# A change to a kernel

A Trainium2 kernel in raw Bass for eight cores. Each change is traced through the code before it is run; then its result is given, and at the end why.

## The inputs

From the reference program:

~~~python
kernel_name = 'mk_recurrent_d1_jaxref_1024_8783a4'
~~~

The reference program's inputs, by name, type and shape, before any split over the cores:

~~~text
L0_attn_x: float32 [8, 4096, 1024]
L0_attn_decay_logit: float32 [1024]
L0_attn_W: float32 [1024, 1024]
L0_attn_b: float32 [1024]
L0_attn_conv_w: float32 [1024, 1, 5]
L0_attn_conv_b: float32 [1024]
L0_ffn_cn_w1: float32 [1024, 1024]
L0_ffn_cn_b1: float32 [1024]
L0_ffn_cn_w2: float32 [1024, 512]
L0_ffn_cn_b2: float32 [512]
L0_ffn_cn_w3: float32 [512, 256]
L0_ffn_cn_b3: float32 [256]
L0_ffn_cn_w4: float32 [256, 1]
L0_ffn_cn_b4: float32 [1]
L0_ffn_gc_w1: float32 [1024, 512]
L0_ffn_gc_b1: float32 [512]
L0_ffn_gc_w2: float32 [512, 256]
L0_ffn_gc_b2: float32 [256]
L0_ffn_gc_w3: float32 [256, 1]
L0_ffn_gc_b3: float32 [1]
L0_ffn_adaptive_range: float32 [1]
~~~

## The kernel

This version passes the check below.

~~~python
import numpy as np
from contextlib import ExitStack
import concourse.bass as bass
import concourse.mybir as mybir
from concourse.bass_utils import run_bass_kernel_spmd
F32 = mybir.dt.float32
BF16 = mybir.dt.bfloat16
AF = mybir.ActivationFunctionType
ALU = mybir.AluOpType
AX = mybir.AxisListType
P = 128
D = 1024
NCH = D // P
T = 4096
TT = 256
NT = T // TT
NB = T // P
EPS = 1e-5
N_CORES = 8
GROUPS = [(0,), (1,), (2, 3), (4, 5), (6, 7), (8, 9), (10, 11), (12, 13), (14,), (15,)]
def group_of(i):
    return [i in g for g in GROUPS].index(True)
SV_DL = 0
SV_BATT = 8
SV_CONVB = 16
SV_B1 = 24
SV_B2 = 32
SV_B3 = 36
SV_GB1 = 38
SV_GB2 = 42
SV_CW = 44
SV_W4 = 84
SV_G3 = 86
SV = 88
def build_nc():
    nc = bass.Bass("TRN2", target_bir_lowering=False)
    xt = nc.dram_tensor("x_t", [NT, P, NCH * TT], F32, kind="ExternalInput").ap()
    xr_h = nc.dram_tensor("x_n", [NT, P, 2 * D], F32, kind="ExternalInput").ap()
    wts_h = nc.dram_tensor("w_ret_t", [4, P, 2 * D], F32, kind="ExternalInput").ap()
    w1_h = nc.dram_tensor("cn_w1", [P, NCH, D], F32, kind="ExternalInput").ap()
    w2_h = nc.dram_tensor("cn_w2", [P, NCH, 512], F32, kind="ExternalInput").ap()
    w3_h = nc.dram_tensor("cn_w3", [P, 4, 256], F32, kind="ExternalInput").ap()
    g1_h = nc.dram_tensor("gc_w1", [P, NCH, 512], F32, kind="ExternalInput").ap()
    g2_h = nc.dram_tensor("gc_w2", [P, 4, 256], F32, kind="ExternalInput").ap()
    sv_h = nc.dram_tensor("svec", [P, SV], F32, kind="ExternalInput").ap()
    sr_h = nc.dram_tensor("srow", [1, 4], F32, kind="ExternalInput").ap()
    yt = nc.dram_tensor("y_t", [NT, P, NCH * TT], F32, kind="ExternalOutput").ap()
    scr = nc.dram_tensor("scr_stats", [NB * 2 * P], F32, kind="Internal").ap()
    uses = [0] * 8
    slot = {}
    held = [None] * 8
    def place(key, bank):
        slot[key] = (bank, uses[bank], held[bank])
        uses[bank] += 1
        held[bank] = key
    held[6] = ("z", 0)
    held[7] = ("z", 1)
    place(("mr", 0), 4)
    place(("mr", 1), 5)
    for j in range(4):
        place(("u", 0, j), (2 * j) % 6)
        place(("v", 0, j), (2 * j + 1) % 6)
    place(("l2", 0, 0, 0), 2)
    place(("l2", 0, 0, 1), 3)
    place(("l3", 0, 0), 4)
    place(("l4", 0, 0), 5)
    for d in range(4):
        place(("a", 0, d), d)
    place("gz", 4)
    place("g1", 5)
    place("g2", 6)
    place("g3", 7)
    for k in range(NT):
        if k > 0:
            place(("a", k, 0), 0)
            place(("a", k, 1), 1)
            place(("a", k, 2), 5)
            place(("a", k, 3), 6)
        place(("l2", k, 1, 0), 2)
        place(("l2", k, 1, 1), 3)
        place(("l3", k, 1), 4)
        place(("l4", k, 1), 7)
        if k + 1 < NT:
            for j in range(4):
                place(("u", k + 1, j), 2 * j)
                place(("v", k + 1, j), 2 * j + 1)
        place(("l2", k, 2, 0), 0)
        place(("l2", k, 2, 1), 1)
        if k + 1 < NT:
            place(("l2", k + 1, 0, 0), 2)
            place(("l2", k + 1, 0, 1), 3)
        place(("l3", k, 2), 4)
        if k + 1 < NT:
            place(("l3", k + 1, 0), 5)
        place(("l4", k, 2), 6)
        if k + 1 < NT:
            place(("l4", k + 1, 0), 7)
    with ExitStack() as ctx:
        e_ = ctx.enter_context
        def sb(name, shape, dt):
            return e_(nc.sbuf_tensor(name, shape, dt))
        def sem(name):
            return e_(nc.semaphore(name))
        wtsb = sb("wtsb", [P, NCH, D], BF16)
        w1b = sb("w1b", [P, NCH, D], BF16)
        w1n = sb("w1n", [P, 4, D], BF16)
        w2b = sb("w2b", [P, NCH, 512], BF16)
        w3b = sb("w3b", [P, 4, 256], BF16)
        w4b = sb("w4b", [P, 2, P], BF16)
        gw2b = sb("gw2b", [P, 4, 256], BF16)
        gw3b = sb("gw3b", [P, 2, P], BF16)
        diag = sb("diag", [P, 40, P], BF16)
        svec = sb("svec_s", [P, SV], F32)
        srb = sb("srb", [P, 4], F32)
        a_t = sb("a_t", [P, NCH], F32)
        a_s = sb("a_s", [P, NCH], F32)
        oma = sb("oma", [P, NCH], F32)
        bsum = sb("bsum", [P, NCH], F32)
        half_b = sb("half_b", [P, 2], F32)
        c0col = sb("c0col", [P, 1], F32)
        c1col = sb("c1col", [P, 1], F32)
        tgf = sb("tgf", [P, 2], F32)
        carry = sb("carry", [P, NCH], F32)
        ones_f = sb("ones_f", [P, P], F32)
        gcvb = sb("gcvb", [P, NCH], BF16)
        gch1b = sb("gch1b", [P, 4], BF16)
        gch2b = sb("gch2b", [P, 2], BF16)
        bnst = sb("bnst", [P, 4, 2, 6], F32)
        sd = sb("sd", [P, NB], F32)
        stat = sb("stat", [P, NB, 2], F32)
        mrT = [sb(f"mrT{i}", [P, 32], F32) for i in range(2)]
        rm = sb("rm", [P, NB], F32)
        rmsum = sb("rmsum", [P, 1], F32)
        MR = sb("MR", [P, 512], F32)
        xn = [sb(f"xn{i}", [P, NCH * TT], F32) for i in range(3)]
        xnb = [sb(f"xnb{i}", [P, NCH, TT + 4], BF16) for i in range(2)]
        scanb = sb("scanb", [P, NCH, TT], F32)
        svb = sb("svb", [P, NCH, TT], BF16)
        Us = sb("Us", [P, NCH, TT], F32)
        Vs = sb("Vs", [P, NCH, TT], F32)
        h1 = [sb(f"h1_{i}", [P, NCH, TT], BF16) for i in range(2)]
        h2 = [sb(f"h2_{i}", [P, 4, TT], BF16) for i in range(2)]
        h3 = [sb(f"h3_{i}", [P, 2, TT], BF16) for i in range(2)]
        pre = sb("pre", [P, 4, 2, TT], F32)
        tk = [sb(f"tk{i}", [P, TT], F32) for i in range(3)]
        kt = [sb(f"kt{i}", [P, TT], F32) for i in range(2)]
        al2 = sb("al2", [P, TT], F32)
        be2 = sb("be2", [P, TT], F32)
        al3 = sb("al3", [P, TT], F32)
        be3 = sb("be3", [P, TT], F32)
        sv_ = [sb(f"sret{i}", [P, NCH * TT], F32) for i in range(2)]
        Zb = sb("Zb", [P, NCH * TT], F32)
        Gb = sb("Gb", [P, NCH * TT], F32)
        xr = [sb(f"xr{i}", [P, NCH * TT], F32) for i in range(2)]
        pb = [e_(nc.psum_tensor(f"pb{i}", [P, 512], F32)) for i in range(8)]
        gw1b = pre[:].rearrange("p a b t -> p (a b t)").bitcast(BF16).rearrange("p (c m) -> p c m", c=NCH)
        ring = [xr[0], xr[1], Zb, Gb, xn[2]]
        z_row = scanb[0:1].rearrange("p c t -> p (c t)")
        spread = scanb[:].rearrange("p c t -> p (c t)")
        ident = Us[:, 0, 0:P]
        def ct(t):
            return t[:].rearrange("p (c t) -> p c t", c=NCH)
        def bl(t):
            return t[:].rearrange("p (b f) -> p b f", b=2)
        s_small = sem("s_small")
        s_w1 = sem("s_w1")
        s_w2 = sem("s_w2")
        s_w3 = sem("s_w3")
        s_g1 = sem("s_g1")
        s_g2 = sem("s_g2")
        s_wst = [sem(f"s_wst{i}") for i in range(2)]
        s_rl = [sem(f"s_rl{i}") for i in range(5)]
        s_x = [sem(f"s_x{i}") for i in range(3)]
        s_mr = sem("s_mr")
        s_scr = sem("s_scr")
        s_xr = [sem(f"s_xr{i}") for i in range(2)]
        s_out = [sem(f"s_out{i}") for i in range(2)]
        s_full = [sem(f"s_full{i}") for i in range(8)]
        s_at = sem("s_at")
        s_set = sem("s_set")
        s_diag = sem("s_diag")
        s_wc = sem("s_wc")
        s_w1n = sem("s_w1n")
        s_id = sem("s_id")
        s_ag = sem("s_ag")
        s_ve = sem("s_ve")
        s_sq = sem("s_sq")
        s_r = sem("s_r")
        s_mrT = sem("s_mrT")
        s_spread = sem("s_spread")
        s_z = sem("s_z")
        s_bn = sem("s_bn")
        s_gd = sem("s_gd")
        s_ga = sem("s_ga")
        s_ln1 = sem("s_ln1")
        s_xn = sem("s_xn")
        s_cast = sem("s_cast")
        s_halo = sem("s_halo")
        s_scan = sem("s_scan")
        s_car = sem("s_car")
        s_sv = sem("s_sv")
        s_ku = sem("s_ku")
        s_uv = sem("s_uv")
        s_h1 = [sem(f"s_h1_{i}") for i in range(3)]
        s_h2 = [sem(f"s_h2_{i}") for i in range(3)]
        s_h3 = [sem(f"s_h3_{i}") for i in range(3)]
        s_tk = [sem(f"s_tk{i}") for i in range(3)]
        s_kd = sem("s_kd")
        s_pm = sem("s_pm")
        s_pre = sem("s_pre")
        s_ev = sem("s_ev")
        s_zm = sem("s_zm")
        s_out3 = sem("s_out3")
        s_tg = sem("s_tg")
        s_f2 = sem("s_f2")
        s_fin = sem("s_fin")
        block = e_(nc.Block())
        def emptied(key):
            if key == "gz":
                return s_gd, 2
            if key in ("g1", "g2", "g3"):
                return s_ga, int(key[1])
            kind, k = key[0], key[1]
            if kind == "z":
                return s_gd, 1
            if kind == "mr":
                return s_xn, k + 1
            if kind == "u":
                return s_ku, 4 * k + key[2] + 1
            if kind == "v":
                return s_uv, 4 * k + key[2] + 1
            if kind == "l2":
                return s_h2[key[2]], 4 * k + 2 * key[3] + 2
            if kind == "l3":
                return s_h3[key[2]], 2 * k + 2
            if kind == "l4":
                return s_tk[key[2]], k + 1
            return s_ev, 4 * k + key[2] + 1
        @block.sync
        def _(sync):
            sync.dma_start(out=svec[:], in_=sv_h).then_inc(s_small, 16)
            sync.dma_start(out=srb[:], in_=sr_h.broadcast_to([P, 4])).then_inc(s_small, 16)
            def ring_load(i):
                if i >= 5:
                    sync.wait_ge(s_z, i - 4)
                sync.dma_start(out=ring[i % 5][:], in_=xr_h[i]).then_inc(s_rl[i % 5], 16)
            def x_load(k):
                sync.dma_start(out=xn[k % 3][:], in_=xt[k]).then_inc(s_x[k % 3], 16)
            def w_load(i):
                if i >= 2:
                    sync.wait_ge(s_wc, i - 1)
                sync.dma_start(out=sv_[i % 2][:], in_=wts_h[i]).then_inc(s_wst[i % 2], 16)
            def mr_load(k):
                if k >= 3:
                    sync.wait_ge(s_xn, k)
                sync.wait_ge(s_scr, 128)
                sync.dma_start(out=MR[:], in_=scr[k * 512:(k + 1) * 512].partition_broadcast(P)).then_inc(s_mr, 16)
            ring_load(0)
            x_load(0)
            ring_load(1)
            ring_load(2)
            x_load(1)
            ring_load(3)
            ring_load(4)
            w_load(0)
            w_load(1)
            for i in range(5, 10):
                ring_load(i)
            w_load(2)
            ring_load(10)
            ring_load(11)
            w_load(3)
            for i in range(12, NT):
                ring_load(i)
            for h in range(2):
                sync.wait_ge(s_mrT, h + 1)
                dst = scr[h * 4096:(h + 1) * 4096].rearrange("(j i q) -> i j q", i=4, q=32)
                for i in range(4):
                    sync.dma_start(out=dst[i], in_=mrT[h][32 * i:32 * i + 32, :]).then_inc(s_scr, 16)
            for k in range(NT + 1):
                if k + 2 < NT:
                    if k == 0:
                        sync.wait_ge(s_z, 15)
                    else:
                        sync.wait_ge(s_out3, k)
                    x_load(k + 2)
                    mr_load(k + 2)
                if k < NT:
                    if k < 2:
                        sync.wait_ge(s_z, NT)
                    else:
                        sync.wait_ge(s_out[k % 2], 16 * (k // 2))
                    sync.dma_start(out=xr[k % 2][:], in_=xt[k]).then_inc(s_xr[k % 2], 16)
                if k >= 1:
                    sync.wait_ge(s_fin, k)
                    sync.dma_start(out=yt[k - 1], in_=xr[(k - 1) % 2][:]).then_inc(s_out[(k - 1) % 2], 16)
            sync.wait_ge(s_out[0], 16 * (NT // 2))
            sync.wait_ge(s_out[1], 16 * (NT // 2))
        @block.gpsimd
        def _(pool):
            pool.dma_start(out=w1b[:], in_=w1_h).then_inc(s_w1, 16)
            pool.memset(ident, 1.0).then_inc(s_id, 1)
            pool.wait_ge(s_id, 1)
            pool.affine_select(out=ident, in_=ident, pattern=[[1, P]], compare_op=ALU.is_equal, fill=0.0,
                               base=0, channel_multiplier=-1).then_inc(s_id, 1)
            pool.wait_ge(s_small, 32)
            for i in range(40):
                d = pool.affine_select(
                    out=diag[:, i, :],
                    in_=svec[:, SV_CW + i:SV_CW + i + 1].broadcast_to([P, P]),
                    pattern=[[1, P]], compare_op=ALU.is_equal, fill=0.0,
                    base=0, channel_multiplier=-1)
            d.then_inc(s_diag, 1)
            def halo(k):
                if k + 1 < NT:
                    pool.wait_ge(s_xn, k + 2)
                    pool.tensor_copy(out=xnb[k % 2][:, :, TT + 2:TT + 4], in_=ct(xn[(k + 1) % 3])[:, :, 0:2])
                    if k >= 1:
                        pool.wait_ge(s_ev, 4 * k)
                    pool.tensor_copy(out=xnb[(k + 1) % 2][:, :, 0:2],
                                     in_=ct(xn[k % 3])[:, :, TT - 2:TT]).then_inc(s_halo, 1)
                else:
                    pool.wait_ge(s_ev, 4 * (k - 1))
                    pool.memset(xnb[k % 2][:, :, TT + 2:TT + 4], 0.0).then_inc(s_halo, 1)
            pool.memset(xnb[0][:, :, 0:2], 0.0)
            pool.wait_ge(s_r, 2)
            pool.dma_start(out=w2b[:], in_=w2_h).then_inc(s_w2, 16)
            pool.dma_start(out=w3b[:], in_=w3_h).then_inc(s_w3, 16)
            halo(0)
            pool.wait_ge(s_r, 4)
            pool.dma_start(out=gw1b, in_=g1_h).then_inc(s_g1, 16)
            pool.dma_start(out=gw2b[:], in_=g2_h).then_inc(s_g2, 16)
            for k in range(1, NT):
                halo(k)
        @block.scalar
        def _(act):
            act.wait_ge(s_small, 32)
            act.activation(out=a_t[:], in_=svec[:, SV_DL:SV_DL + 8], func=AF.Tanh, scale=0.5).then_inc(s_at, 1)
            def filled(key):
                b, before, _ = slot[key]
                act.wait_ge(s_full[b], before + 1)
                return pb[b]
            def root(g):
                a, b = 2 * GROUPS[g][0], 2 * GROUPS[g][-1] + 2
                act.wait_ge(s_ve, g + 1)
                act.activation(out=sd[:, a:b], in_=sd[:, a:b], func=AF.Sqrt).then_inc(s_sq, 1)
            def cast_x(k):
                act.wait_ge(s_xn, k + 1)
                act.activation(out=xnb[k % 2][:, :, 2:TT + 2], in_=ct(xn[k % 3]), func=AF.Copy).then_inc(s_cast, 1)
            def cast_scan(k):
                act.wait_ge(s_scan, k + 1)
                act.activation(out=svb[:], in_=scanb[:], func=AF.Copy).then_inc(s_sv, 1)
            def gelu_u(k, j):
                bank = filled(("u", k, j))
                for m in (0, 1):
                    act.activation(out=h1[1][:, 2 * j + m, :], in_=bank[:, m * TT:(m + 1) * TT], func=AF.Gelu,
                                   bias=svec[:, SV_B1 + 2 * j + m:SV_B1 + 2 * j + m + 1]).then_inc(s_h1[0], 1)
            def keep_uv(k, j):
                bank = filled(("u", k, j))
                if k >= 1:
                    act.wait_ge(s_pre, 8 * (k - 1) + 4 + j + 1)
                act.activation(out=Us[:, 2 * j:2 * j + 2, :], in_=bank[:].rearrange("p (c t) -> p c t", c=2),
                               func=AF.Copy).then_inc(s_ku, 1)
                bank = filled(("v", k, j))
                act.activation(out=Vs[:, 2 * j:2 * j + 2, :], in_=bank[:].rearrange("p (c t) -> p c t", c=2),
                               func=AF.Copy).then_inc(s_uv, 1)
            def gelu_pre(k, c, j):
                n = 8 * k + 4 * (c - 1) + j
                act.wait_ge(s_pre, n + 1)
                for m in (0, 1):
                    act.activation(out=h1[0][:, 2 * j + m, :], in_=pre[:, n % 4, m, :], func=AF.Gelu,
                                   bias=svec[:, SV_B1 + 2 * j + m:SV_B1 + 2 * j + m + 1]).then_inc(s_h1[c], 1)
            def gelu2(k, c, d):
                bank = filled(("l2", k, c, d))
                for m in (0, 1):
                    e = 2 * d + m
                    act.activation(out=h2[c == 0][:, e, :], in_=bank[:, m * TT:(m + 1) * TT], func=AF.Gelu,
                                   bias=svec[:, SV_B2 + e:SV_B2 + e + 1]).then_inc(s_h2[c], 1)
            def gelu3(k, c):
                bank = filled(("l3", k, c))
                for m in (0, 1):
                    act.activation(out=h3[c == 0][:, m, :], in_=bank[:, m * TT:(m + 1) * TT], func=AF.Gelu,
                                   bias=svec[:, SV_B3 + m:SV_B3 + m + 1]).then_inc(s_h3[c], 1)
            def tanh_k(k, c):
                bank = filled(("l4", k, c))
                act.activation(out=tk[c][:], in_=bank[:, 0:TT], func=AF.Tanh, scale=0.5,
                               bias=half_b[:, 0:1]).then_inc(s_tk[c], 1)
            def evict(k, d):
                bank = filled(("a", k, d))
                if d == 0 and k >= 2:
                    act.wait_ge(s_fin, k - 1)
                for m in (0, 1):
                    e = 2 * d + m
                    a = act.activation(out=ct(sv_[k % 2])[:, e, :], in_=bank[:, m * TT:(m + 1) * TT],
                                       func=AF.Identity, bias=bsum[:, e:e + 1])
                a.then_inc(s_ev, 1)
            def tanh_out(k):
                act.wait_ge(s_out3, k + 1)
                if k >= 1:
                    act.wait_ge(s_fin, k)
                act.activation(out=Gb[:], in_=Zb[:], func=AF.Silu).then_inc(s_tg, 1)
            act.wait_ge(s_set, 1)
            root(0)
            root(1)
            cast_x(0)
            root(2)
            for j in range(4):
                gelu_u(0, j)
                keep_uv(0, j)
                if j == 1:
                    root(3)
            root(4)
            cast_x(1)
            cast_scan(0)
            gelu2(0, 0, 0)
            gelu2(0, 0, 1)
            gelu3(0, 0)
            tanh_k(0, 0)
            for g in range(5, 10):
                root(g)
            evict(0, 0)
            evict(0, 1)
            bank = filled("g1")
            for m in range(4):
                a = act.activation(out=gch1b[:, m:m + 1], in_=bank[:, m:m + 1], func=AF.Gelu,
                                   bias=svec[:, SV_GB1 + m:SV_GB1 + m + 1])
            a.then_inc(s_ga, 1)
            evict(0, 2)
            bank = filled("g2")
            for m in range(2):
                a = act.activation(out=gch2b[:, m:m + 1], in_=bank[:, m:m + 1], func=AF.Gelu,
                                   bias=svec[:, SV_GB2 + m:SV_GB2 + m + 1])
            a.then_inc(s_ga, 1)
            evict(0, 3)
            bank = filled("g3")
            act.activation(out=tgf[:, 0:1], in_=bank[:, 0:1], func=AF.Tanh, scale=0.5,
                           bias=half_b[:, 1:2]).then_inc(s_ga, 1)
            for k in range(NT):
                gelu_pre(k, 1, 0)
                if k >= 1:
                    evict(k, 0)
                gelu_pre(k, 1, 1)
                if k >= 1:
                    evict(k, 1)
                gelu_pre(k, 1, 2)
                gelu_pre(k, 1, 3)
                if k >= 1:
                    evict(k, 2)
                    if k + 1 < NT:
                        cast_x(k + 1)
                gelu2(k, 1, 0)
                gelu2(k, 1, 1)
                gelu3(k, 1)
                if k >= 1:
                    evict(k, 3)
                tanh_k(k, 1)
                if k >= 1:
                    tanh_out(k - 1)
                for j in range(4):
                    if k + 1 < NT:
                        gelu_u(k + 1, j)
                    gelu_pre(k, 2, j)
                    if k + 1 < NT:
                        keep_uv(k + 1, j)
                if k + 1 < NT:
                    cast_scan(k + 1)
                gelu2(k, 2, 0)
                gelu2(k, 2, 1)
                if k + 1 < NT:
                    gelu2(k + 1, 0, 0)
                    gelu2(k + 1, 0, 1)
                gelu3(k, 2)
                if k + 1 < NT:
                    gelu3(k + 1, 0)
                tanh_k(k, 2)
                if k + 1 < NT:
                    tanh_k(k + 1, 0)
            tanh_out(NT - 1)
        @block.vector
        def _(dve):
            dve.wait_ge(s_at, 1)
            dve.tensor_scalar(out=a_s[:], in0=a_t[:], scalar1=0.5, scalar2=0.5, op0=ALU.mult, op1=ALU.add)
            dve.tensor_scalar(out=oma[:], in0=a_t[:], scalar1=-0.5, scalar2=0.5, op0=ALU.mult, op1=ALU.add)
            dve.wait_ge(s_small, 32)
            dve.scalar_tensor_tensor(out=bsum[:], in0=svec[:, SV_BATT:SV_BATT + 8], scalar=1.0,
                                     in1=svec[:, SV_CONVB:SV_CONVB + 8], op0=ALU.mult, op1=ALU.add)
            dve.tensor_scalar(out=half_b[:], in0=srb[:, 0:2], scalar1=0.5, scalar2=None, op0=ALU.mult)
            for cc in range(2):
                dve.tensor_copy(out=w4b[:, cc, :], in_=svec[:, SV_W4 + cc:SV_W4 + cc + 1].broadcast_to([P, P]))
                dve.tensor_copy(out=gw3b[:, cc, :], in_=svec[:, SV_G3 + cc:SV_G3 + cc + 1].broadcast_to([P, P]))
            dve.memset(ones_f[:], 1.0)
            dve.memset(carry[:], 0.0).then_inc(s_set, 1)
            dve.wait_ge(s_set, 1)
            def stats(g):
                for i in GROUPS[g]:
                    dve.wait_ge(s_rl[i % 5], 16 * (i // 5 + 1))
                    for b in range(2):
                        for h in range(2):
                            n = dve.bn_stats(out=bnst[:, 2 * (i % 2) + b, h, :],
                                             in_=bl(ring[i % 5])[:, b, h * 512:(h + 1) * 512])
                n.then_inc(s_bn, 1)
                dve.wait_ge(s_bn, g + 1)
                for i in GROUPS[g]:
                    for b in range(2):
                        n = dve.bn_aggr(out=stat[:, 2 * i + b, :], in_=bnst[:, 2 * (i % 2) + b, :, :])
                n.then_inc(s_ag, 1)
                dve.wait_ge(s_ag, g + 1)
                a, b = 2 * GROUPS[g][0], 2 * GROUPS[g][-1] + 2
                dve.tensor_scalar(out=sd[:, a:b], in0=stat[:, a:b, 1], scalar1=float(EPS),
                                  scalar2=None, op0=ALU.add).then_inc(s_ve, 1)
            def inverse(g):
                a, b = 2 * GROUPS[g][0], 2 * GROUPS[g][-1] + 2
                dve.wait_ge(s_sq, g + 1)
                dve.reciprocal(out=stat[:, a:b, 1], in_=sd[:, a:b]).then_inc(s_r, 1)
            def turn(h):
                dve.wait_ge(s_r, group_of(8 * h + 7) + 1)
                dve.transpose(out=mrT[h][:],
                              in_=stat[:, 16 * h:16 * h + 16, :].rearrange("p b s -> p (b s)")).then_inc(s_mrT, 1)
            def spread_out(k):
                dve.wait_ge(s_id, 2)
                dve.wait_ge(s_r, group_of(k) + 1)
                for b in range(2):
                    for s in range(2):
                        n = 4 * k + 2 * b + s
                        i = dve.tensor_scalar(out=spread[:, n * P:(n + 1) * P], in0=ident,
                                              scalar1=stat[:, 2 * k + b, s:s + 1], scalar2=None, op0=ALU.mult)
                i.then_inc(s_spread, 1)
            def normalise(k):
                x4 = xn[k % 3][:].rearrange("p (c b q) -> p c b q", c=NCH, b=2)
                if k < 2:
                    dve.wait_ge(s_full[4 + k], slot[("mr", k)][1] + 1)
                    mr4 = pb[4 + k][:].rearrange("p (b s q) -> p b s q", b=2, s=2)
                else:
                    dve.wait_ge(s_mr, 16 * (k - 1))
                    mr4 = MR[:].rearrange("p (b s q) -> p b s q", b=2, s=2)
                dve.wait_ge(s_x[k % 3], 16 * (k // 3 + 1))
                dve.tensor_sub(out=x4, in0=x4,
                               in1=mr4[:, :, 0, :].unsqueeze(1).broadcast_to([P, NCH, 2, P])).then_inc(s_ln1, 1)
                dve.wait_ge(s_ln1, k + 1)
                dve.tensor_mul(out=x4, in0=x4,
                               in1=mr4[:, :, 1, :].unsqueeze(1).broadcast_to([P, NCH, 2, P])).then_inc(s_xn, 1)
            def scan(k):
                dve.wait_ge(s_xn, max(k + 1, 2))
                if k >= 1:
                    dve.wait_ge(s_sv, k)
                    dve.wait_ge(s_car, k)
                for c in range(NCH):
                    s = dve.tensor_tensor_scan(
                        out=scanb[:, c, :], data0=a_s[:, c:c + 1].broadcast_to([P, TT]),
                        data1=ct(xn[k % 3])[:, c, :], initial=carry[:, c:c + 1], op0=ALU.mult, op1=ALU.add)
                s.then_inc(s_scan, 1)
                dve.wait_ge(s_scan, k + 1)
                dve.tensor_copy(out=carry[:], in_=scanb[:, :, TT - 1]).then_inc(s_car, 1)
            def scale_w(i):
                dve.wait_ge(s_wst[i % 2], 16 * (i // 2 + 1))
                for b in range(2):
                    c = 2 * i + b
                    w = dve.tensor_scalar(out=wtsb[:, c, :], in0=bl(sv_[i % 2])[:, b, :],
                                          scalar1=oma[:, c:c + 1], scalar2=None, op0=ALU.mult)
                w.then_inc(s_wc, 1)
            n_kd = [0]
            def settle(inst):
                inst.then_inc(s_kd, 1)
                n_kd[0] += 1
                dve.wait_ge(s_kd, n_kd[0])
            def pair(t):
                return t[:].unsqueeze(1).broadcast_to([P, 2, TT])
            def whole(t):
                return t[:].unsqueeze(1).broadcast_to([P, NCH, TT])
            def coupling(c):
                return dve.tensor_scalar(out=tk[c][:], in0=tk[c][:], scalar1=c1col[:], scalar2=c0col[:],
                                         op0=ALU.mult, op1=ALU.add)
            def cycle1(k):
                dve.wait_ge(s_tk[0], k + 1)
                settle(coupling(0))
                def mul(j):
                    n = 8 * k + j
                    dve.wait_ge(s_uv, 4 * k + j + 1)
                    if k >= 1:
                        dve.wait_ge(s_h1[2], 8 * (k - 1) + 2 * j + 2)
                    dve.tensor_mul(out=pre[:, n % 4, :, :], in0=pair(tk[0]),
                                   in1=Vs[:, 2 * j:2 * j + 2, :]).then_inc(s_pm, 1)
                def add(j):
                    n = 8 * k + j
                    dve.wait_ge(s_pm, n + 1)
                    dve.tensor_add(out=pre[:, n % 4, :, :], in0=pre[:, n % 4, :, :],
                                   in1=Us[:, 2 * j:2 * j + 2, :]).then_inc(s_pre, 1)
                mul(0)
                for j in range(4):
                    if j + 1 < 4:
                        mul(j + 1)
                    add(j)
            def cycle2(k):
                dve.wait_ge(s_tk[1], k + 1)
                settle(coupling(1))
                dve.tensor_add(out=be2[:], in0=tk[0][:], in1=tk[1][:])
                settle(dve.tensor_mul(out=kt[0][:], in0=tk[0][:], in1=tk[1][:]))
                settle(dve.tensor_scalar(out=al2[:], in0=kt[0][:], scalar1=-1.0, scalar2=1.0,
                                         op0=ALU.mult, op1=ALU.add))
                def mul(j):
                    n = 8 * k + 4 + j
                    dve.wait_ge(s_h1[1], 8 * k + 2 * j + 2)
                    dve.tensor_mul(out=pre[:, n % 4, :, :], in0=pair(al2), in1=Us[:, 2 * j:2 * j + 2, :])
                    dve.tensor_mul(out=Vs[:, 2 * j:2 * j + 2, :], in0=pair(be2),
                                   in1=Vs[:, 2 * j:2 * j + 2, :]).then_inc(s_pm, 1)
                def add(j):
                    n = 8 * k + 4 + j
                    dve.wait_ge(s_pm, n + 1)
                    dve.tensor_add(out=pre[:, n % 4, :, :], in0=pre[:, n % 4, :, :],
                                   in1=Vs[:, 2 * j:2 * j + 2, :]).then_inc(s_pre, 1)
                mul(0)
                for j in range(4):
                    if j + 1 < 4:
                        mul(j + 1)
                    add(j)
            def rotate(k):
                x = xn[k % 3]
                dve.wait_ge(s_tk[2], k + 1)
                settle(coupling(2))
                dve.tensor_mul(out=kt[0][:], in0=tk[2][:], in1=be2[:])
                settle(dve.tensor_mul(out=kt[1][:], in0=tk[2][:], in1=al2[:]))
                dve.tensor_sub(out=al3[:], in0=al2[:], in1=kt[0][:])
                settle(dve.tensor_add(out=be3[:], in0=be2[:], in1=kt[1][:]))
                dve.tensor_mul(out=ct(Zb), in0=whole(al3), in1=ct(x))
                dve.wait_ge(s_halo, k + 1)
                dve.wait_ge(s_cast, k + 1)
                dve.tensor_mul(out=ct(x), in0=whole(be3), in1=ct(x)).then_inc(s_zm, 1)
                dve.wait_ge(s_zm, k + 1)
                dve.tensor_add(out=ct(Zb)[:, 0:2, :], in0=ct(Zb)[:, 0:2, :], in1=ct(x)[:, 4:6, :])
                dve.tensor_sub(out=ct(Zb)[:, 2:4, :], in0=ct(Zb)[:, 2:4, :], in1=ct(x)[:, 6:8, :])
                dve.tensor_sub(out=ct(Zb)[:, 4:6, :], in0=ct(Zb)[:, 4:6, :], in1=ct(x)[:, 0:2, :])
                dve.tensor_add(out=ct(Zb)[:, 6:8, :], in0=ct(Zb)[:, 6:8, :],
                               in1=ct(x)[:, 2:4, :]).then_inc(s_out3, 1)
            def finish(k):
                dve.wait_ge(s_tg, k + 1)
                dve.wait_ge(s_ev, 4 * k + 4)
                dve.tensor_mul(out=Gb[:], in0=Gb[:], in1=sv_[k % 2][:]).then_inc(s_f2, 1)
                dve.wait_ge(s_f2, k + 1)
                dve.wait_ge(s_xr[k % 2], 16 * (k // 2 + 1))
                dve.tensor_add(out=xr[k % 2][:], in0=Gb[:], in1=xr[k % 2][:]).then_inc(s_fin, 1)
            stats(0)
            inverse(0)
            spread_out(0)
            stats(1)
            inverse(1)
            spread_out(1)
            normalise(0)
            dve.wait_ge(s_w1, 16)
            dve.tensor_scalar(out=w1n[:], in0=w1b[:, 2:6, :], scalar1=-1.0, scalar2=None,
                              op0=ALU.mult).then_inc(s_w1n, 1)
            stats(2)
            inverse(2)
            normalise(1)
            scan(0)
            stats(3)
            inverse(3)
            scale_w(0)
            scale_w(1)
            stats(4)
            inverse(4)
            turn(0)
            stats(5)
            inverse(5)
            scale_w(2)
            stats(6)
            inverse(6)
            scale_w(3)
            for g in range(7, 10):
                stats(g)
                inverse(g)
            turn(1)
            dve.wait_ge(s_r, len(GROUPS))
            settle(dve.tensor_mul(out=rm[:], in0=stat[:, :, 0], in1=stat[:, :, 1]))
            dve.reduce_sum(out=rmsum[:], in_=rm[:], axis=AX.X)
            dve.wait_ge(s_sv, 1)
            dve.wait_ge(s_car, 1)
            dve.wait_ge(s_z, NT)
            for h in range(2):
                i = dve.tensor_copy(out=z_row[:, h * 512:(h + 1) * 512], in_=pb[6 + h][0:1, :])
            i.then_inc(s_gd, 1)
            dve.wait_ge(s_full[4], slot["gz"][1] + 1)
            dve.tensor_scalar(out=gcvb[:], in0=pb[4][:, 0:8], scalar1=pb[4][:, 8:9], scalar2=float(1.0 / T),
                              op0=ALU.subtract, op1=ALU.mult).then_inc(s_gd, 1)
            dve.wait_ge(s_ga, 3)
            settle(dve.tensor_mul(out=tgf[:, 1:2], in0=tgf[:, 0:1], in1=srb[:, 2:3]))
            dve.tensor_scalar(out=c0col[:], in0=tgf[:, 1:2], scalar1=0.7, scalar2=0.1, op0=ALU.mult, op1=ALU.add)
            settle(dve.tensor_scalar(out=c1col[:], in0=srb[:, 2:3], scalar1=0.3, scalar2=None, op0=ALU.mult))
            for k in range(NT):
                cycle1(k)
                if k >= 1:
                    rotate(k - 1)
                cycle2(k)
                if k + 1 < NT:
                    scan(k + 1)
                if k + 2 < NT:
                    normalise(k + 2)
                if k >= 1:
                    finish(k - 1)
            rotate(NT - 1)
            finish(NT - 1)
        @block.tensor
        def _(pe):
            def empty(key):
                b, _, before = slot[key]
                if before is not None:
                    pe.wait_ge(*emptied(before))
                return pb[b], s_full[b]
            def z_sum(i):
                pe.wait_ge(s_r, group_of(i) + 1)
                for b in range(2):
                    for h in range(2):
                        n = 2 * i + b
                        m = pe.matmul(out=pb[6 + h][0:1, :], lhsT=stat[:, n, 1:2],
                                      rhs=bl(ring[i % 5])[:, b, h * 512:(h + 1) * 512],
                                      start=(n == 0), stop=(n == NB - 1))
                m.then_inc(s_z, 1)
            def spread_rows(k):
                bank, full = empty(("mr", k))
                pe.wait_ge(s_spread, k + 1)
                for n in range(4):
                    i = pe.matmul(out=bank[:, n * P:(n + 1) * P], lhsT=ones_f[:],
                                  rhs=spread[:, (4 * k + n) * P:(4 * k + n + 1) * P], start=True, stop=True)
                i.then_inc(full, 1)
            def u_net(k, j):
                bank, full = empty(("u", k, j))
                x = xnb[k % 2]
                for m in (0, 1):
                    e = slice((2 * j + m) * P, (2 * j + m + 1) * P)
                    for cc in range(NCH):
                        i = pe.matmul(out=bank[:, m * TT:(m + 1) * TT], lhsT=w1b[:, cc, e],
                                      rhs=x[:, cc, 2:TT + 2], start=(cc == 0), stop=(cc == NCH - 1))
                i.then_inc(full, 1)
            def v_net(k, j):
                bank, full = empty(("v", k, j))
                x = xnb[k % 2]
                for m in (0, 1):
                    e = slice((2 * j + m) * P, (2 * j + m + 1) * P)
                    parts = [(w1b[:, 0, e], 4), (w1b[:, 1, e], 5), (w1n[:, 0, e], 6), (w1n[:, 1, e], 7),
                             (w1n[:, 2, e], 0), (w1n[:, 3, e], 1), (w1b[:, 6, e], 2), (w1b[:, 7, e], 3)]
                    for n, (w, cc) in enumerate(parts):
                        i = pe.matmul(out=bank[:, m * TT:(m + 1) * TT], lhsT=w, rhs=x[:, cc, 2:TT + 2],
                                      start=(n == 0), stop=(n == NCH - 1))
                i.then_inc(full, 1)
            def layer2(k, c):
                for d in range(2):
                    bank, full = empty(("l2", k, c, d))
                    for m in (0, 1):
                        e = 2 * d + m
                        for cc in range(NCH):
                            if e == 0 and cc % 2 == 0:
                                pe.wait_ge(s_h1[c], 8 * k + cc + 2)
                            i = pe.matmul(out=bank[:, m * TT:(m + 1) * TT], lhsT=w2b[:, cc, e * P:(e + 1) * P],
                                          rhs=h1[c == 0][:, cc, :], start=(cc == 0), stop=(cc == NCH - 1))
                    i.then_inc(full, 1)
            def layer3(k, c):
                bank, full = empty(("l3", k, c))
                for m in (0, 1):
                    for cc in range(4):
                        if m == 0 and cc % 2 == 0:
                            pe.wait_ge(s_h2[c], 4 * k + cc + 2)
                        i = pe.matmul(out=bank[:, m * TT:(m + 1) * TT], lhsT=w3b[:, cc, m * P:(m + 1) * P],
                                      rhs=h2[c == 0][:, cc, :], start=(cc == 0), stop=(cc == 3))
                i.then_inc(full, 1)
            def layer4(k, c):
                bank, full = empty(("l4", k, c))
                for cc in range(2):
                    pe.wait_ge(s_h3[c], 2 * k + cc + 1)
                    i = pe.matmul(out=bank[:, 0:TT], lhsT=w4b[:, cc, :], rhs=h3[c == 0][:, cc, :],
                                  start=(cc == 0), stop=(cc == 1))
                i.then_inc(full, 1)
            def attention(k, e):
                key = ("a", k, e // 2)
                bank, full = empty(key) if e % 2 == 0 else (pb[slot[key][0]], s_full[slot[key][0]])
                if e == 0:
                    pe.wait_ge(s_sv, k + 1)
                    pe.wait_ge(s_halo, k + 1)
                o = bank[:, (e % 2) * TT:(e % 2 + 1) * TT]
                for c in range(NCH):
                    pe.matmul(out=o, lhsT=wtsb[:, c, e * P:(e + 1) * P], rhs=svb[:, c, :],
                              start=(c == 0), stop=False)
                for t in range(5):
                    i = pe.matmul(out=o, lhsT=diag[:, e * 5 + t, :], rhs=xnb[k % 2][:, e, t:t + TT],
                                  start=False, stop=(t == 4))
                if e % 2 == 1:
                    i.then_inc(full, 1)
            pe.wait_ge(s_set, 1)
            spread_rows(0)
            z_sum(0)
            spread_rows(1)
            z_sum(1)
            z_sum(2)
            pe.wait_ge(s_w1, 16)
            pe.wait_ge(s_w1n, 1)
            pe.wait_ge(s_cast, 1)
            u_net(0, 0)
            v_net(0, 0)
            u_net(0, 1)
            v_net(0, 1)
            z_sum(3)
            u_net(0, 2)
            v_net(0, 2)
            u_net(0, 3)
            v_net(0, 3)
            for i in range(4, 7):
                z_sum(i)
            pe.wait_ge(s_w2, 16)
            layer2(0, 0)
            pe.wait_ge(s_w3, 16)
            layer3(0, 0)
            layer4(0, 0)
            for i in range(7, 12):
                z_sum(i)
            pe.wait_ge(s_wc, 4)
            pe.wait_ge(s_diag, 1)
            attention(0, 0)
            attention(0, 1)
            z_sum(12)
            z_sum(13)
            attention(0, 2)
            attention(0, 3)
            for i in range(14, NT):
                z_sum(i)
            bank, full = empty("gz")
            pe.wait_ge(s_gd, 1)
            for c in range(NCH):
                pe.matmul(out=bank[:, c:c + 1], lhsT=z_row[:, c * P:(c + 1) * P], rhs=ones_f[0:1, 0:1],
                          start=True, stop=True)
            pe.matmul(out=bank[:, 8:9], lhsT=ones_f[:], rhs=rmsum[:], start=True, stop=True).then_inc(full, 1)
            attention(0, 4)
            attention(0, 5)
            bank, full = empty("g1")
            pe.wait_ge(s_gd, 2)
            pe.wait_ge(s_g1, 16)
            for m in range(4):
                for c in range(NCH):
                    i = pe.matmul(out=bank[:, m:m + 1], lhsT=gw1b[:, c, m * P:(m + 1) * P],
                                  rhs=gcvb[:, c:c + 1], start=(c == 0), stop=(c == NCH - 1))
            i.then_inc(full, 1)
            attention(0, 6)
            bank, full = empty("g2")
            pe.wait_ge(s_ga, 1)
            pe.wait_ge(s_g2, 16)
            for m in range(2):
                for c in range(4):
                    i = pe.matmul(out=bank[:, m:m + 1], lhsT=gw2b[:, c, m * P:(m + 1) * P],
                                  rhs=gch1b[:, c:c + 1], start=(c == 0), stop=(c == 3))
            i.then_inc(full, 1)
            attention(0, 7)
            bank, full = empty("g3")
            pe.wait_ge(s_ga, 2)
            for c in range(2):
                i = pe.matmul(out=bank[:, 0:1], lhsT=gw3b[:, c, :], rhs=gch2b[:, c:c + 1],
                              start=(c == 0), stop=(c == 1))
            i.then_inc(full, 1)
            for k in range(NT):
                if k >= 1:
                    for e in range(6):
                        attention(k, e)
                layer2(k, 1)
                if k >= 1:
                    attention(k, 6)
                layer3(k, 1)
                if k >= 1:
                    attention(k, 7)
                layer4(k, 1)
                if k + 1 < NT:
                    pe.wait_ge(s_cast, k + 2)
                    for j in range(4):
                        u_net(k + 1, j)
                        v_net(k + 1, j)
                layer2(k, 2)
                if k + 1 < NT:
                    layer2(k + 1, 0)
                layer3(k, 2)
                if k + 1 < NT:
                    layer3(k + 1, 0)
                layer4(k, 2)
                if k + 1 < NT:
                    layer4(k + 1, 0)
    return nc
def kernel(**inputs):
    x = np.asarray(inputs["L0_attn_x"], dtype=np.float32)
    W = np.asarray(inputs["L0_attn_W"], dtype=np.float32)
    svec = np.zeros((P, SV), dtype=np.float32)
    def col_layout(v, nch):
        return np.ascontiguousarray(np.asarray(v, dtype=np.float32).reshape(nch, P).T)
    svec[:, SV_DL:SV_DL + 8] = col_layout(inputs["L0_attn_decay_logit"], 8)
    svec[:, SV_BATT:SV_BATT + 8] = col_layout(inputs["L0_attn_b"], 8)
    svec[:, SV_CONVB:SV_CONVB + 8] = col_layout(inputs["L0_attn_conv_b"], 8)
    svec[:, SV_B1:SV_B1 + 8] = col_layout(inputs["L0_ffn_cn_b1"], 8)
    svec[:, SV_B2:SV_B2 + 4] = col_layout(inputs["L0_ffn_cn_b2"], 4)
    svec[:, SV_B3:SV_B3 + 2] = col_layout(inputs["L0_ffn_cn_b3"], 2)
    svec[:, SV_GB1:SV_GB1 + 4] = col_layout(inputs["L0_ffn_gc_b1"], 4)
    svec[:, SV_GB2:SV_GB2 + 2] = col_layout(inputs["L0_ffn_gc_b2"], 2)
    cw = np.asarray(inputs["L0_attn_conv_w"], np.float32).reshape(D, 5)
    svec[:, SV_CW:SV_CW + 40] = cw.reshape(NCH, P, 5).transpose(1, 0, 2).reshape(P, 40)
    svec[:, SV_W4:SV_W4 + 2] = col_layout(inputs["L0_ffn_cn_w4"], 2)
    svec[:, SV_G3:SV_G3 + 2] = col_layout(inputs["L0_ffn_gc_w3"], 2)
    srow = np.zeros((1, 4), dtype=np.float32)
    srow[0, 0] = np.asarray(inputs["L0_ffn_cn_b4"], np.float32).reshape(())
    srow[0, 1] = np.asarray(inputs["L0_ffn_gc_b3"], np.float32).reshape(())
    srow[0, 2] = np.asarray(inputs["L0_ffn_adaptive_range"], np.float32).reshape(())
    def w_layout(w, nch):
        w = np.asarray(w, np.float32)
        return np.ascontiguousarray(w.reshape(nch, P, w.shape[1]).transpose(1, 0, 2))
    common = {
        "w_ret_t": np.ascontiguousarray(
            W.T.reshape(4, 2, P, D).transpose(0, 2, 1, 3).reshape(4, P, 2 * D)),
        "cn_w1": w_layout(inputs["L0_ffn_cn_w1"], NCH),
        "cn_w2": w_layout(inputs["L0_ffn_cn_w2"], NCH),
        "cn_w3": w_layout(inputs["L0_ffn_cn_w3"], 4),
        "gc_w1": w_layout(inputs["L0_ffn_gc_w1"], NCH),
        "gc_w2": w_layout(inputs["L0_ffn_gc_w2"], 4),
        "svec": svec,
        "srow": srow,
    }
    in_maps = []
    for b in range(N_CORES):
        m = dict(common)
        m["x_t"] = np.ascontiguousarray(
            x[b].T.reshape(NCH, P, NT, TT).transpose(2, 1, 0, 3).reshape(NT, P, NCH * TT))
        m["x_n"] = np.ascontiguousarray(
            x[b].reshape(NT, 2, P, D).transpose(0, 2, 1, 3).reshape(NT, P, 2 * D))
        in_maps.append(m)
    nc = build_nc()
    res = run_bass_kernel_spmd(nc, in_maps, core_ids=list(range(N_CORES)))
    outs = []
    for r in res.results:
        yt = np.asarray(r["y_t"]).reshape(NT, P, NCH, TT).transpose(2, 1, 0, 3)
        outs.append(yt.reshape(D, T).T)
    out = np.stack(outs, axis=0)
    return np.ascontiguousarray(out).astype(np.float32)
~~~

## The check

Each version is built for the chip and then run in the instruction-level simulator with its race detector on. The run must end, and the outputs must be finite and agree with the reference within bounds. A version can fail by a data race, a semaphore race, a deadlock, NaN or inf, wrong values, a read of memory that it has not written, or a refusal by the build. The simulator fills memory that was never written with NaN and refuses most reads of bytes that still belong to an earlier tile.

## Change 1, to the kernel above

~~~diff
--- before.py
+++ after.py
@@ -195,10 +195,12 @@
         s_ln1 = sem("s_ln1")
         s_xn = sem("s_xn")
         s_cast = sem("s_cast")
+        s_castd = [sem(f"s_castd{i}") for i in range(2)]
         s_halo = sem("s_halo")
         s_scan = sem("s_scan")
         s_car = sem("s_car")
         s_sv = sem("s_sv")
+        s_svd = sem("s_svd")
         s_ku = sem("s_ku")
         s_uv = sem("s_uv")
         s_h1 = [sem(f"s_h1_{i}") for i in range(3)]
@@ -215,6 +217,10 @@
         s_f2 = sem("s_f2")
         s_fin = sem("s_fin")
         block = e_(nc.Block())
+        def cast_done(k):
+            return (s_cast, k + 1) if k < 2 else (s_castd[k % 2], 16 * (k // 2))
+        def scan_cast_done(k):
+            return (s_sv, 1) if k == 0 else (s_svd, 16 * k)
         def emptied(key):
             if key == "gz":
                 return s_gd, 2
@@ -330,8 +336,20 @@
             pool.wait_ge(s_r, 4)
             pool.dma_start(out=gw1b, in_=g1_h).then_inc(s_g1, 16)
             pool.dma_start(out=gw2b[:], in_=g2_h).then_inc(s_g2, 16)
-            for k in range(1, NT):
-                halo(k)
+            def cast_x(k):
+                pool.wait_ge(s_xn, k + 1)
+                pool.wait_ge(s_ev, 4 * (k - 1))
+                pool.dma_start(out=xnb[k % 2][:, :, 2:TT + 2], in_=ct(xn[k % 3])).then_inc(s_castd[k % 2], 16)
+            def cast_scan(k):
+                pool.wait_ge(s_scan, k + 1)
+                pool.wait_ge(s_ev, 4 * k)
+                pool.dma_start(out=svb[:], in_=scanb[:]).then_inc(s_svd, 16)
+            for k in range(NT):
+                if 2 <= k + 1 < NT:
+                    cast_x(k + 1)
+                if k + 1 < NT:
+                    cast_scan(k + 1)
+                    halo(k + 1)
         @block.scalar
         def _(act):
             act.wait_ge(s_small, 32)
@@ -446,8 +464,6 @@
                 gelu_pre(k, 1, 3)
                 if k >= 1:
                     evict(k, 2)
-                    if k + 1 < NT:
-                        cast_x(k + 1)
                 gelu2(k, 1, 0)
                 gelu2(k, 1, 1)
                 gelu3(k, 1)
@@ -462,8 +478,6 @@
                     gelu_pre(k, 2, j)
                     if k + 1 < NT:
                         keep_uv(k + 1, j)
-                if k + 1 < NT:
-                    cast_scan(k + 1)
                 gelu2(k, 2, 0)
                 gelu2(k, 2, 1)
                 if k + 1 < NT:
@@ -542,7 +556,7 @@
             def scan(k):
                 dve.wait_ge(s_xn, max(k + 1, 2))
                 if k >= 1:
-                    dve.wait_ge(s_sv, k)
+                    dve.wait_ge(*scan_cast_done(k - 1))
                     dve.wait_ge(s_car, k)
                 for c in range(NCH):
                     s = dve.tensor_tensor_scan(
@@ -623,7 +637,7 @@
                 settle(dve.tensor_add(out=be3[:], in0=be2[:], in1=kt[1][:]))
                 dve.tensor_mul(out=ct(Zb), in0=whole(al3), in1=ct(x))
                 dve.wait_ge(s_halo, k + 1)
-                dve.wait_ge(s_cast, k + 1)
+                dve.wait_ge(*cast_done(k))
                 dve.tensor_mul(out=ct(x), in0=whole(be3), in1=ct(x)).then_inc(s_zm, 1)
                 dve.wait_ge(s_zm, k + 1)
                 dve.tensor_add(out=ct(Zb)[:, 0:2, :], in0=ct(Zb)[:, 0:2, :], in1=ct(x)[:, 4:6, :])
@@ -672,7 +686,7 @@
             dve.wait_ge(s_r, len(GROUPS))
             settle(dve.tensor_mul(out=rm[:], in0=stat[:, :, 0], in1=stat[:, :, 1]))
             dve.reduce_sum(out=rmsum[:], in_=rm[:], axis=AX.X)
-            dve.wait_ge(s_sv, 1)
+            dve.wait_ge(*scan_cast_done(0))
             dve.wait_ge(s_car, 1)
             dve.wait_ge(s_z, NT)
             for h in range(2):
@@ -772,7 +786,7 @@
                 key = ("a", k, e // 2)
                 bank, full = empty(key) if e % 2 == 0 else (pb[slot[key][0]], s_full[slot[key][0]])
                 if e == 0:
-                    pe.wait_ge(s_sv, k + 1)
+                    pe.wait_ge(*scan_cast_done(k))
                     pe.wait_ge(s_halo, k + 1)
                 o = bank[:, (e % 2) * TT:(e % 2 + 1) * TT]
                 for c in range(NCH):
@@ -791,7 +805,7 @@
             z_sum(2)
             pe.wait_ge(s_w1, 16)
             pe.wait_ge(s_w1n, 1)
-            pe.wait_ge(s_cast, 1)
+            pe.wait_ge(*cast_done(0))
             u_net(0, 0)
             v_net(0, 0)
             u_net(0, 1)
@@ -864,7 +878,7 @@
                     attention(k, 7)
                 layer4(k, 1)
                 if k + 1 < NT:
-                    pe.wait_ge(s_cast, k + 2)
+                    pe.wait_ge(*cast_done(k + 1))
                     for j in range(4):
                         u_net(k + 1, j)
                         v_net(k + 1, j)
~~~

### Trace

**Step 1. The diff in order.**
- Semaphores: `s_castd[0..1]` and `s_svd` are added.
- Helpers: `cast_done(k)` and `scan_cast_done(k)` return a (semaphore, value) pair.
- Pool: the tail loop of `halo(1..15)` becomes a loop issuing `cast_x`, `cast_scan` and `halo`. The casts are DMAs float32 to bf16, `xn[k%3]` to `xnb[k%2]` columns 2..257, and `scanb` to `svb`.
- ACT: the in-loop `cast_x(k+1)` and `cast_scan(k+1)` go. The prologue `cast_x(0)`, `cast_x(1)` and `cast_scan(0)` stay.
- DVE: waits in `scan`, in `rotate` and before `z_row` use the helpers.
- PE: waits in `attention`, before `u_net(0,0)` and before `u_net(k+1)` use the helpers.

**Step 2. Do the counts match the increments?** Pool runs `if 2 <= k + 1 < NT: cast_x(k + 1)`, so casts 2..15 are DMAs. Even ones 2,4,..,14 add 7×16=112 to `s_castd[0]`; odd ones 3,..,15 add 112 to `s_castd[1]`. `cast_done(2)` is 16, `cast_done(3)` is 16, `cast_done(8)` is 64, and `cast_done(15)` is 16*7=112. `cast_done(0)` and `cast_done(1)` ask `s_cast` for 1 and 2, which ACT's two remaining casts supply. `cast_scan(1..15)` gives `s_svd` 240, and `scan_cast_done(15)` asks 240. `s_sv` reaches only 1, and the only remaining request on it is 1. Halo: one call before the loop, then 1..15, so `s_halo` reaches 16 as needed by `rotate(15)`. All agree.

**Step 3. Are the DMAs legal?** They are issued from GpSimd. The Trainium skill's DMA page ties a dtype cast to the software path, which is this queue. Both sides are SBUF with 128 partitions in dim 0. The destination of `cast_x` is [128, 8, 256] with row step 260 elements, starting 4 bytes in, aligned for bf16; the last dim is contiguous. Each destination run is 512 bytes. `svb[:]` and `scanb[:]` have equal shapes. Nothing steps partitions in a later dim.

**Step 4. Can `s_svd` be met by a later DMA's partial increments?** Two DMAs in flight on one semaphore would make a wait of 16·k unreliable. DMA k+1 needs `pool.wait_ge(s_scan, k + 2)`. `scan(k+1)` on DVE first waits `scan_cast_done(k)`, which is `s_svd` 16k for k>=1. Trip k=1: DMA 2 needs `s_scan` 3, `scan(2)` needs `s_svd` 16, so DMA 1 has fully landed. The same chain holds to DMA 15. The DVE wait in `scan` closes it.

**Step 5. The same question for `s_castd`.** Casts 2 and 4 share slot 0. `cast_x(4)` waits `s_ev` 4*3=12, meaning `evict(2,3)`. That needs `attention(2,7)`, which follows PE's wait `cast_done(2)` in PE trip 1. Thus cast 4 cannot be issued before cast 2 completes. For 13 and 15: `s_ev` 56 needs attention 13, after `cast_done(13)`. Closed by program order on PE.

**Step 6. Overwriting `svb` and `xnb` while still read.** `cast_scan(k)` waits `s_ev` 4k, so all evictions of attention k-1 are complete. Each eviction waits its bank's `s_full`, put on the last matmul; matmuls complete in program order. For k=1 the value is 4, the four prologue evictions, and ACT's own `cast_scan(0)` precedes them through `scan_cast_done(0)`. `cast_x(k)` waits `s_ev` 4(k-1), so attention k-2, the last reader of `xnb[k%2]`, is over; `u_net(k-2)` and `v_net(k-2)` precede it on PE. Both write-after-read cases are ordered.

**Step 7. Sources of the DMAs.** `cast_x(k)` reads `xn[k%3]` after `s_xn` k+1. The next writer is `rotate(k)`, whose in-place `tensor_mul(out=ct(x)...` follows `dve.wait_ge(*cast_done(k))`; the first Zb multiply only reads x. `x_load(k+3)` waits `s_out3` k+1, after that. `scanb` is rewritten by `scan(k+1)` after `scan_cast_done(k)`; the carry copy only reads. `z_row`, written in `scanb`, has `scan_cast_done(0)` in front, and PE's read ends before `s_gd` 2, which DVE has passed through `s_full[4]`.

**Step 8. Neighbours on Pool.** A DMA in flight writes columns 2..257 while `halo` copies write 0..1 and 258..259 of the same rows. These byte ranges are disjoint (4..515 against 0..3 and 516..519). PE's `u_net` reads 2..257 only. Attention reads 0..259 after `s_halo` k+1 and after the cast wait from trip k-1. For k=1 that earlier cast wait is `s_cast` 2. No overlap is left open.

**Step 9. Deadlock over the new Pool order?** Trip 0: `cast_scan(1)` needs `s_scan` 2 (`scan(1)`, DVE trip 0) and `s_ev` 4 (prologue). `halo(1)` needs `s_xn` 3, from `normalise(2)` after `scan(1)`. `scan(1)` needs only `s_sv` 1. Trip 1: `cast_x(2)` needs `s_xn` 3 and `s_ev` 4, both already available; PE waits for it in trip 1 after `layer4(1,1)`. `cast_scan(2)` needs `scan(2)` and `s_ev` 8; the latter needs `attention(1)`, which needs `s_svd` 16 and `s_halo` 2, both from trip 0. `rotate(0)` in DVE trip 1 needs `s_halo` 1, given before the loop. Middle, k=7: `rotate(6)` needs `halo(6)`, Pool trip 5, which needs `s_xn` 8 from DVE trip 5 and `s_ev` 24 from ACT trip 5. Last, trip 14: `cast_x(15)` needs `s_ev` 56, `cast_scan(15)` needs `s_ev` 60, and `halo(15)` needs 56. Trip 15 issues nothing. Every need looks backwards.

**Step 10. Did any code lean on ACT's removed position?** The old waits on `s_cast` and `s_sv` also implied earlier ACT work. PSUM banks have their own waits in `empty`. `Us` and `Vs` are guarded by `s_pre`; `sv_` by `s_fin`; `Zb` by `finish(k-1)` waiting `s_tg` before `rotate(k)`. `h1[1]` is rewritten by `gelu_u(k+1)` only after a filled bank that PE issues after `layer2(k,0)`. `tk[1]` for k+1 follows `cycle1(k+1)`, later on DVE than `cycle2(k)`. None needs the removed instructions.

**Step 11. Weighing.** No fault has been found. The riskiest new access is the DMA write of `svb` on a shared `s_svd`; `pool.wait_ge(s_ev, 4 * k)` and DVE's `scan_cast_done(k - 1)` close it. Some doubt remains over how SBUF-to-SBUF casting DMAs are handled by the builder. The forecast is a pass.

Verdict before the run: it passes the check (chance of passing: 89 in 100).

### Result

The version passed the check. It also gave the right result on a Trainium2 chip.

## Why change 1 passed

A near version failed with a semaphore race:

~~~text
SemaphoreRace: Pool (I-304) increments semaphore 149:s_castd from 16 to 32 and is not ordered after PE (I-4770)'s wait for it >= 16, which can be met by Pool (I-294) (incremented it to 16) and also by this update: on hardware the wait may pass after either.
~~~

From that version to this one:

~~~diff
--- before.py
+++ after.py
@@ -196,5 +196,5 @@
         s_xn = sem("s_xn")
         s_cast = sem("s_cast")
-        s_castd = sem("s_castd")
+        s_castd = [sem(f"s_castd{i}") for i in range(2)]
         s_halo = sem("s_halo")
         s_scan = sem("s_scan")
@@ -219,5 +219,5 @@
         block = e_(nc.Block())
         def cast_done(k):
-            return (s_cast, k + 1) if k < 2 else (s_castd, 16 * (k - 1))
+            return (s_cast, k + 1) if k < 2 else (s_castd[k % 2], 16 * (k // 2))
         def scan_cast_done(k):
             return (s_sv, 1) if k == 0 else (s_svd, 16 * k)
@@ -340,5 +340,5 @@
                 pool.wait_ge(s_xn, k + 1)
                 pool.wait_ge(s_ev, 4 * (k - 1))
-                pool.dma_start(out=xnb[k % 2][:, :, 2:TT + 2], in_=ct(xn[k % 3])).then_inc(s_castd, 16)
+                pool.dma_start(out=xnb[k % 2][:, :, 2:TT + 2], in_=ct(xn[k % 3])).then_inc(s_castd[k % 2], 16)
             def cast_scan(k):
                 pool.wait_ge(s_scan, k + 1)
~~~

The weak place is a completion count shared by DMAs that can be in flight together. `cast_x(k)` is held by `s_xn` k+1 and `s_ev` 4(k-1), neither of which waits for cast k-1. Cast 3 needs `s_ev` 8, which comes from attention(1,7). PE issues that before its trip-1 wait `cast_done(2)`, so casts 2 and 3 can overlap.

With one `s_castd`, PE's wait for 16 could be met by increments of either. The message says this: I-304 raises 16 to 32 and is not ordered after I-4770's wait, which I-294 was to meet. These are likely casts 3 and 2 and PE's `cast_done(2)`.

`then_inc(s_castd[k % 2], 16)` and `16 * (k // 2)` separate them. The next cast on slot 0 is cast 4, which waits for `s_ev` 12. That needs attention(2,7), which PE issues after the wait for cast 2, so each count of 16 names one DMA.

The rule stands in the message. The DMA page of the Trainium skill gives the reason: engines finish independently, so each in-flight slot needs its own semaphore. `s_svd` may stay single, because `scan(k+1)` waits `scan_cast_done(k)` before cast k+1 can start.

The trace in hindsight. The forecast was right, and step 5 decided it: `s_ev` 12 puts cast 4 behind PE's wait for cast 2. Step 5 did not name the other waiter, `rotate(2)`, but cast 2 has completed before cast 4 is issued, so a count of 16 there still means cast 2.

Step 9 says "`scan(1)` needs only `s_sv` 1"; it also waits for `s_xn` 2 and `s_car` 1, both given earlier, so its conclusion stands. The other counts recount correctly: 112 per slot, 240 on `s_svd`, 16 on `s_halo`, and bytes 4..515.

The doubt in step 11 about the builder's SBUF-to-SBUF casting DMA is settled by the pass and the chip run. No step rested on left-out lines.

To carry over. When a cast moves from an engine to DMAs, check whether the next DMA on the same semaphore can be issued both before a consumer's wait for the earlier one and before the earlier one has completed. If it can, one running count does not identify which DMA landed; slots whose reuse is ordered behind that wait do.
